# DLRM tower: one next-tile look-up moved into the opening sequence, per-table one-hot semaphores, and fewer keep-warm matmuls

A Trainium2 kernel in raw Bass, reviewed for correctness before it was run.

## The reference

~~~python
import numpy as np
import jax
import jax.numpy as jnp
def _softmax(x, axis=-1):
    return jax.nn.softmax(x, axis=axis)
def _gelu(x):
    return jax.nn.gelu(x, approximate=True)
def _silu(x):
    return jax.nn.silu(x)
def _sigmoid(x):
    return jax.nn.sigmoid(x)
def _layernorm(x, axis=-1, eps=1e-05):
    m = jnp.mean(x, axis=axis, keepdims=True)
    v = jnp.var(x, axis=axis, keepdims=True)
    return (x - m) / jnp.sqrt(v + eps)
def _scatter_add(tgt, idx, src, axis=0):
    return tgt.at[idx].add(src)
def _segment_sum(src, seg, n):
    return jax.ops.segment_sum(src, seg, n)
kernel_name = 'mk_dlrm_tower_d1_rec_r8_ae8f63'
def setup_inputs(seed: int=0):
    np.random.seed(seed)
    _w = jnp.asarray
    def _rec_inputs():
        import jax
        import jax.numpy as jnp
        _tk = jax.random.key(seed)
        dense_ctx = jax.random.normal(jax.random.fold_in(_tk, 190), (512, 16), jnp.float32)
        ids = jnp.stack([jax.random.randint(jax.random.fold_in(_tk, 200 + f), (512,), 0, v, jnp.int32) for f, v in enumerate([1000, 125000, 12500, 1000, 12500, 1250, 1000, 12500, 1250, 1000, 1250, 1250, 12500, 12500, 1000, 12500, 1250, 1000, 1250, 12500, 1000, 1000, 12500, 1000, 1000, 1000, 1000])], axis=1)
        tbl_0 = 0.05 * jax.random.normal(jax.random.fold_in(_tk, 500 + 0), (1000, 128), jnp.float32)
        tbl_1 = 0.05 * jax.random.normal(jax.random.fold_in(_tk, 500 + 1), (125000, 128), jnp.float32)
        tbl_2 = 0.05 * jax.random.normal(jax.random.fold_in(_tk, 500 + 2), (12500, 128), jnp.float32)
        tbl_3 = 0.05 * jax.random.normal(jax.random.fold_in(_tk, 500 + 3), (1000, 128), jnp.float32)
        tbl_4 = 0.05 * jax.random.normal(jax.random.fold_in(_tk, 500 + 4), (12500, 128), jnp.float32)
        tbl_5 = 0.05 * jax.random.normal(jax.random.fold_in(_tk, 500 + 5), (1250, 128), jnp.float32)
        tbl_6 = 0.05 * jax.random.normal(jax.random.fold_in(_tk, 500 + 6), (1000, 128), jnp.float32)
        tbl_7 = 0.05 * jax.random.normal(jax.random.fold_in(_tk, 500 + 7), (12500, 128), jnp.float32)
        tbl_8 = 0.05 * jax.random.normal(jax.random.fold_in(_tk, 500 + 8), (1250, 128), jnp.float32)
        tbl_9 = 0.05 * jax.random.normal(jax.random.fold_in(_tk, 500 + 9), (1000, 128), jnp.float32)
        tbl_10 = 0.05 * jax.random.normal(jax.random.fold_in(_tk, 500 + 10), (1250, 128), jnp.float32)
        tbl_11 = 0.05 * jax.random.normal(jax.random.fold_in(_tk, 500 + 11), (1250, 128), jnp.float32)
        tbl_12 = 0.05 * jax.random.normal(jax.random.fold_in(_tk, 500 + 12), (12500, 128), jnp.float32)
        tbl_13 = 0.05 * jax.random.normal(jax.random.fold_in(_tk, 500 + 13), (12500, 128), jnp.float32)
        tbl_14 = 0.05 * jax.random.normal(jax.random.fold_in(_tk, 500 + 14), (1000, 128), jnp.float32)
        tbl_15 = 0.05 * jax.random.normal(jax.random.fold_in(_tk, 500 + 15), (12500, 128), jnp.float32)
        tbl_16 = 0.05 * jax.random.normal(jax.random.fold_in(_tk, 500 + 16), (1250, 128), jnp.float32)
        tbl_17 = 0.05 * jax.random.normal(jax.random.fold_in(_tk, 500 + 17), (1000, 128), jnp.float32)
        tbl_18 = 0.05 * jax.random.normal(jax.random.fold_in(_tk, 500 + 18), (1250, 128), jnp.float32)
        tbl_19 = 0.05 * jax.random.normal(jax.random.fold_in(_tk, 500 + 19), (12500, 128), jnp.float32)
        tbl_20 = 0.05 * jax.random.normal(jax.random.fold_in(_tk, 500 + 20), (1000, 128), jnp.float32)
        tbl_21 = 0.05 * jax.random.normal(jax.random.fold_in(_tk, 500 + 21), (1000, 128), jnp.float32)
        tbl_22 = 0.05 * jax.random.normal(jax.random.fold_in(_tk, 500 + 22), (12500, 128), jnp.float32)
        tbl_23 = 0.05 * jax.random.normal(jax.random.fold_in(_tk, 500 + 23), (1000, 128), jnp.float32)
        tbl_24 = 0.05 * jax.random.normal(jax.random.fold_in(_tk, 500 + 24), (1000, 128), jnp.float32)
        tbl_25 = 0.05 * jax.random.normal(jax.random.fold_in(_tk, 500 + 25), (1000, 128), jnp.float32)
        tbl_26 = 0.05 * jax.random.normal(jax.random.fold_in(_tk, 500 + 26), (1000, 128), jnp.float32)
        _rk = jax.random.fold_in(_tk, 7)
        W_top1 = 0.0521996 * jax.random.normal(jax.random.fold_in(_tk, 801), (367, 512), jnp.float32)
        W_top2 = 0.0441942 * jax.random.normal(jax.random.fold_in(_tk, 802), (512, 256), jnp.float32)
        W_top3 = 0.0625 * jax.random.normal(jax.random.fold_in(_tk, 803), (256, 1), jnp.float32)
        b_top1 = jnp.zeros((512,), jnp.float32)
        b_top2 = jnp.zeros((256,), jnp.float32)
        return (dense_ctx, ids, tbl_0, tbl_1, tbl_2, tbl_3, tbl_4, tbl_5, tbl_6, tbl_7, tbl_8, tbl_9, tbl_10, tbl_11, tbl_12, tbl_13, tbl_14, tbl_15, tbl_16, tbl_17, tbl_18, tbl_19, tbl_20, tbl_21, tbl_22, tbl_23, tbl_24, tbl_25, tbl_26, W_top1, b_top1, W_top2, b_top2, W_top3)
    dense_ctx, ids, tbl_0, tbl_1, tbl_2, tbl_3, tbl_4, tbl_5, tbl_6, tbl_7, tbl_8, tbl_9, tbl_10, tbl_11, tbl_12, tbl_13, tbl_14, tbl_15, tbl_16, tbl_17, tbl_18, tbl_19, tbl_20, tbl_21, tbl_22, tbl_23, tbl_24, tbl_25, tbl_26, W_top1, b_top1, W_top2, b_top2, W_top3 = _rec_inputs()
    def _L0_rec_setup():
        import jax, jax.numpy as jnp
        import numpy as np
        B, F, D = (2048, 27, 128)
        _TRIL_I, _TRIL_J = np.tril_indices(F, k=-1)
        key = jax.random.key(seed)
        features = jax.random.normal(key, (B, F, D), dtype=jnp.float32)
        return {'features': features}
    _L0_rec_all = _L0_rec_setup()
    _L0_rec_in = {k: v for k, v in _L0_rec_all.items() if k in ()}
    del _L0_rec_all
    return {'dense_ctx': dense_ctx, 'ids': ids, 'tbl_0': tbl_0, 'tbl_1': tbl_1, 'tbl_2': tbl_2, 'tbl_3': tbl_3, 'tbl_4': tbl_4, 'tbl_5': tbl_5, 'tbl_6': tbl_6, 'tbl_7': tbl_7, 'tbl_8': tbl_8, 'tbl_9': tbl_9, 'tbl_10': tbl_10, 'tbl_11': tbl_11, 'tbl_12': tbl_12, 'tbl_13': tbl_13, 'tbl_14': tbl_14, 'tbl_15': tbl_15, 'tbl_16': tbl_16, 'tbl_17': tbl_17, 'tbl_18': tbl_18, 'tbl_19': tbl_19, 'tbl_20': tbl_20, 'tbl_21': tbl_21, 'tbl_22': tbl_22, 'tbl_23': tbl_23, 'tbl_24': tbl_24, 'tbl_25': tbl_25, 'tbl_26': tbl_26, 'W_top1': W_top1, 'b_top1': b_top1, 'W_top2': W_top2, 'b_top2': b_top2, 'W_top3': W_top3}
def reference(dense_ctx, ids, tbl_0, tbl_1, tbl_2, tbl_3, tbl_4, tbl_5, tbl_6, tbl_7, tbl_8, tbl_9, tbl_10, tbl_11, tbl_12, tbl_13, tbl_14, tbl_15, tbl_16, tbl_17, tbl_18, tbl_19, tbl_20, tbl_21, tbl_22, tbl_23, tbl_24, tbl_25, tbl_26, W_top1, b_top1, W_top2, b_top2, W_top3):
    import jax
    import jax.numpy as jnp
    def _L0_rec_ref(features):
        import jax, jax.numpy as jnp
        import numpy as np
        B, F, D = (2048, 27, 128)
        _TRIL_I, _TRIL_J = np.tril_indices(F, k=-1)
        xactions = jnp.einsum('bfd,bgd->bfg', features, features)
        activations = xactions[:, _TRIL_I, _TRIL_J]
        return activations
    e = jnp.stack([tbl_0[ids[:, 0]], tbl_1[ids[:, 1]], tbl_2[ids[:, 2]], tbl_3[ids[:, 3]], tbl_4[ids[:, 4]], tbl_5[ids[:, 5]], tbl_6[ids[:, 6]], tbl_7[ids[:, 7]], tbl_8[ids[:, 8]], tbl_9[ids[:, 9]], tbl_10[ids[:, 10]], tbl_11[ids[:, 11]], tbl_12[ids[:, 12]], tbl_13[ids[:, 13]], tbl_14[ids[:, 14]], tbl_15[ids[:, 15]], tbl_16[ids[:, 16]], tbl_17[ids[:, 17]], tbl_18[ids[:, 18]], tbl_19[ids[:, 19]], tbl_20[ids[:, 20]], tbl_21[ids[:, 21]], tbl_22[ids[:, 22]], tbl_23[ids[:, 23]], tbl_24[ids[:, 24]], tbl_25[ids[:, 25]], tbl_26[ids[:, 26]]], axis=1)
    z = _L0_rec_ref(e)
    z = z.reshape(z.shape[0], -1)
    h = jnp.concatenate([z, dense_ctx], axis=1)
    h = jnp.maximum(h @ W_top1 + b_top1, 0.0)
    h = jnp.maximum(h @ W_top2 + b_top2, 0.0)
    y = h @ W_top3
    return y
_drawn_inputs = setup_inputs
def setup_inputs(seed=0):
    import zlib
    import numpy as np
    out = dict(_drawn_inputs(seed))
    spreads = {'b_top1': (0.0, 0.1), 'b_top2': (0.0, 0.1)}
    factors = {}
    for name, (base, spread) in spreads.items():
        noise = np.random.default_rng([zlib.crc32(name.encode()), seed]).standard_normal(out[name].shape)
        drawn = base * np.exp(spread * noise) if base else spread * noise
        out[name] = jnp.asarray(drawn.astype(out[name].dtype))
    for name, factor in factors.items():
        out[name] = (out[name] * factor).astype(out[name].dtype)
    return out
~~~

## The kernel before

This version passed the check below.

~~~python
from contextlib import ExitStack
import concourse.bass as bass
from concourse import mybir
F32 = mybir.dt.float32
F16 = mybir.dt.float16
BF16 = mybir.dt.bfloat16
I32 = mybir.dt.int32
U32 = mybir.dt.uint32
ALU = mybir.AluOpType
ACT = mybir.ActivationFunctionType
P = 128
DMA = 16
FEATURES = 27
GROUP = 4
LOOKED_UP = [range(0, 9, 3), range(14, 20, 3)]
GATHERED = [range(1, 13, 3), range(2, 14, 3), range(9, 21, 3), range(13, 25, 3), range(23, 27), range(20, 22)]
FIRST = ["u0", "u1", "u2", "g0", "u3", "g1", "u4", "g2", "g3", "u5", "g4", "u6"]
LAST_LOOK_UP = 3
KEEP_WARM = 12
SIDE = FEATURES - 1
PER_BANK = 16
CHUNKS = 8
def pair_of(i):
    return i * (i - 1) // 2
def span(group):
    return slice(group[0], group[-1] + 1, group.step)
def build(nc, dense_ctx, ids, tables, W_top1, b_top1, W_top2, b_top2, W_top3, y):
    batch, n_dense = dense_ctx.shape
    d = tables[0].shape[1]
    n_in, n_h1 = W_top1.shape
    n_h2 = W_top2.shape[1]
    pairs = pair_of(FEATURES)
    tiles = batch // P
    k1 = [(k, min(P, n_in - k)) for k in range(0, n_in, P)]
    m1, m2 = n_h1 // P, n_h2 // P
    half1 = m1 // 2
    zt_cut = len(k1) - 1
    k_last = k1[-1][1]
    rounds = P // PER_BANK
    half_rounds = rounds // 2
    assert m2 == 2 and d == P and n_in == pairs + n_dense
    looked_groups = [*LOOKED_UP, GATHERED[-1]]
    looked = [f for group in looked_groups for f in group]
    gathered = [f for group in GATHERED for f in group]
    n_look = len(looked) - len(GATHERED[-1])
    assert sorted(looked[:n_look] + gathered) == list(range(FEATURES))
    rows = tables[looked[0]].shape[0]
    assert all(tables[f].shape[0] == rows for f in looked) and rows % CHUNKS == 0 and rows <= 2048
    V = rows // CHUNKS
    V16 = V // 16 * 16
    dve_banks = (len(GATHERED) + 1) // 2
    act_banks = len(GATHERED) // 2
    n_tables = len(looked)
    last_group = len(GATHERED) - 1
    group_of = [g for g, group in enumerate(looked_groups) for _ in group]
    place_of = [n for group in looked_groups for n in range(len(group))]
    with ExitStack() as ctx:
        def sb(name, shape, dt=F32):
            return ctx.enter_context(nc.sbuf_tensor(name, shape, dt))
        def ps(name, shape):
            return ctx.enter_context(nc.psum_tensor(name, shape, F32))
        def sem(name):
            return ctx.enter_context(nc.semaphore(name))
        ident = sb("ident", [P, P])
        ident16 = sb("ident16", [P, P], F16)
        vocab_col = sb("vocab_col", [V, CHUNKS], I32)
        vocab = sb("vocab", [V, CHUNKS, P], F16)
        ids_all = sb("ids_all", [P, tiles, FEATURES], I32)
        ids16 = sb("ids16", [P, n_tables, tiles], F16)
        ids_row = sb("ids_row", [V, n_tables, batch], F16)
        onehot = sb("onehot", [V, n_tables, CHUNKS, P], BF16)
        tbl = sb("tbl", [V, n_tables, CHUNKS, d])
        rest = sb("rest", [V, n_tables, CHUNKS, d])
        third = sb("third", [V, n_tables, CHUNKS, d], BF16)
        X = sb("X", [P, 2, len(gathered), d])
        ET = sb("ET", [P, P, FEATURES])
        G = sb("G", [SIDE, SIDE, P])
        Z = sb("Z", [P, n_in])
        ZT = sb("ZT", [P, len(k1), P])
        h1T = sb("h1T", [P, m1, P])
        h2T = sb("h2T", [P, m2, P])
        w1 = sb("w1", [P, len(k1), n_h1])
        w2 = sb("w2", [P, m1, n_h2])
        w3 = sb("w3", [P, m2])
        b1 = sb("b1", [P, m1])
        b2 = sb("b2", [P, m2])
        y_sb = sb("y_sb", [P, tiles])
        ps_x = [ps(f"ps_x{i}", [P, GROUP, P]) for i in range(2)]
        ps_l = [ps(f"ps_l{i}", [P, GROUP, P]) for i in range(2)]
        ps_g = [ps(f"ps_g{i}", [P, GROUP, P]) for i in range(2)]
        ps_m = [ps(f"ps_m{i}", [P, GROUP, P]) for i in range(2)]
        ps_z = ps_m[0][:, :, :].rearrange("p a b -> p (a b)")
        ps_zt = ps_m
        ps_h1 = ps_g
        ps_h2 = ps_m
        ps_y = ps_g[0]
        ps_look = [*ps_l, ps_x[last_group % 2]]
        ps_ids = [*ps_x, *ps_l, *ps_g, ps_m[0]]
        def high(x):
            return x.bitcast(BF16)[:, 1::2]
        ident_zero, ident_ready, ident16_ready = sem("ident_zero"), sem("ident_ready"), sem("ident16_ready")
        numbered, vocab_ready = sem("numbered"), sem("vocab_ready")
        ids_in, ids16_ready = sem("ids_in"), sem("ids16_ready")
        ids_spread = sem("ids_spread")
        row_ready = sem("row_ready")
        tbl_in = [sem(f"tbl_in{k}") for k in range(n_tables)]
        rest_ready, third_ready = sem("rest_ready"), sem("third_ready")
        onehot_ready = sem("onehot_ready")
        looked_up = [sem(f"looked_up{k}") for k in range(n_look)]
        x_in = [[sem(f"x_in{b}{g}") for g in range(len(GATHERED))] for b in range(2)]
        dense_in, w1_in, w2_in, small_in = sem("dense_in"), sem("w1_in"), sem("w2_in"), sem("small_in")
        turned = [sem(f"turned{g}") for g in range(len(GATHERED))]
        et_x = [sem("et_x_dve"), sem("et_x_act")]
        et_l = [sem("et_l_dve"), sem("et_l_act")]
        dots = sem("dots")
        g_dve, g_act = sem("g_dve"), sem("g_act")
        z_laid = sem("z_laid")
        z_kept = sem("z_kept")
        z_turned = sem("z_turned")
        zt_dve, zt_act = sem("zt_dve"), sem("zt_act")
        h1_done = sem("h1_done")
        h1_dve, h1_act = sem("h1_dve"), sem("h1_act")
        h2_done = sem("h2_done")
        h2_dve, h2_act = sem("h2_dve"), sem("h2_act")
        y_done, y_kept, y_out = sem("y_done"), sem("y_kept"), sem("y_out")
        dense_tiles = dense_ctx.rearrange("(p t) c -> t p c", t=tiles)
        block = ctx.enter_context(nc.Block())
        @block.sync
        def _(sp):
            sp.dma_start(ids_all[:, :, :], ids.rearrange("(p t) f -> p t f", t=tiles)).then_inc(ids_in, DMA)
            for k, f in enumerate(looked):
                table = tables[f].rearrange("(v c) d -> v (c d)", c=CHUNKS)
                to = tbl[:, k, :, :].rearrange("v c d -> v (c d)")
                sp.dma_start(to[0:V16, :], table[0:V16, :]).then_inc(tbl_in[k], DMA)
                sp.dma_start(to[V16:V, :], table[V16:V, :]).then_inc(tbl_in[k], DMA)
            sp.dma_start(Z[:, pairs:n_in], dense_tiles[0, :, :]).then_inc(dense_in, DMA)
            for c, (k, kn) in enumerate(k1):
                sp.dma_start(w1[0:kn, c, :], W_top1[k:k + kn, :]).then_inc(w1_in, DMA)
            sp.dma_start(w2[:, :, :], W_top2.rearrange("(c p) n -> p c n", p=P)).then_inc(w2_in, DMA)
            with sp.Fori(1, tiles) as t:
                sp.wait_ge(z_turned, t)
                sp.dma_start(Z[:, pairs:n_in], dense_tiles[t, :, :]).then_inc(dense_in, DMA)
            sp.wait_ge(y_kept, tiles)
            sp.dma_start(y.rearrange("(p t) o -> p (t o)", t=tiles), y_sb[:, :]).then_inc(y_out, DMA)
            sp.wait_ge(y_out, DMA)
        @block.gpsimd
        def _(pool):
            pool.memset(ident[:, :], 0.0).then_inc(ident_zero, 1)
            pool.iota(vocab_col[:, :], pattern=[[1, CHUNKS]], base=0, channel_multiplier=CHUNKS).then_inc(numbered, 1)
            pool.wait_ge(ident_zero, 1)
            pool.affine_select(out=ident[:, :], in_=ident[:, :], compare_op=ALU.not_equal, fill=1.0,
                               base=0, pattern=[[-1, P]], channel_multiplier=1).then_inc(ident_ready, 1)
            pool.wait_ge(ids_in, DMA)
            for t in range(tiles):
                q = 0
                for g, group in enumerate(GATHERED if t else GATHERED[:-1]):
                    if t >= 2:
                        pool.wait_ge(turned[g], t - 1)
                    for f in group:
                        pool.indirect_dma_start(
                            out=X[:, t % 2, q, :], out_offset=None, in_=tables[f][:, :],
                            in_offset=bass.IndirectOffsetOnAxis(ap=ids_all[:, t, f:f + 1].bitcast(U32), axis=0),
                        ).then_inc(x_in[t % 2][g], DMA)
                        q += 1
        @block.tensor
        def _(pe):
            def look_up(k, half, t):
                g, n = group_of[k], place_of[k]
                if half == 0:
                    if n == 0 and t:
                        pe.wait_ge(et_l[g], t)
                    if k == n_look:
                        pe.wait_ge(et_x[last_group % 2], last_group // 2)
                    if t == 0:
                        pe.wait_ge(third_ready, k + 1)
                    pe.wait_ge(onehot_ready, (n_tables + (t - 1) * n_look if t else 0) + k + 1)
                for c in range(half * CHUNKS // 2, (half + 1) * CHUNKS // 2):
                    for part, values in enumerate((high(tbl[:, k, c, :]), high(rest[:, k, c, :]), third[:, k, c, :])):
                        last = pe.matmul(ps_look[g][:, n, :], values, onehot[:, k, c, :],
                                         start=(c == 0 and part == 0), stop=(c == CHUNKS - 1 and part == 2))
                if half and k < n_look:
                    last.then_inc(looked_up[k], 1)
                elif half and k == n_tables - 1:
                    last.then_inc(turned[last_group], 1)
            def turn(g, t):
                group = GATHERED[g]
                q = sum(len(x) for x in GATHERED[:g])
                loads = t // 2 + 1 if t % 2 or g < last_group else t // 2
                pe.wait_ge(x_in[t % 2][g], loads * DMA * len(group))
                before = t * (dve_banks, act_banks)[g % 2] + g // 2
                if before:
                    pe.wait_ge(et_x[g % 2], before)
                for n in range(len(group)):
                    last = pe.transpose(ps_x[g % 2][:, n, :], X[:, t % 2, q + n, :], ident[:, :])
                last.then_inc(turned[g], 1)
            def products(t):
                todo = [(k, half) for k in range(n_look) for half in range(2)] if t + 1 < tiles else []
                def look_up_next():
                    if todo:
                        look_up(*todo.pop(0), t + 1)
                    elif t + 1 == tiles:
                        for _ in range(KEEP_WARM):
                            pe.matmul(ps_l[0][:, 0, :], ident16[:, :], ident16[:, :], start=True, stop=True)
                if todo:
                    look_up_next()
                pe.wait_ge(et_x[0], (t + 1) * dve_banks)
                pe.wait_ge(et_x[1], (t + 1) * act_banks)
                pe.wait_ge(et_l[0], t + 1)
                pe.wait_ge(et_l[1], t + 1)
                if t:
                    pe.wait_ge(y_kept, t)
                for r in range(rounds):
                    if r >= 2:
                        pe.wait_ge((g_dve, g_act)[r % 2], t * half_rounds + r // 2)
                    bank = ps_g[r % 2][:, :, :].rearrange("p a b -> p (a b)")
                    for n in range(PER_BANK):
                        p = r * PER_BANK + n
                        last = pe.matmul(bank[0:SIDE, n * SIDE:(n + 1) * SIDE], ET[:, p, 0:SIDE],
                                         ET[:, p, 1:FEATURES], start=True, stop=True)
                    last.then_inc(dots, 1)
                look_up_next()
                pe.wait_ge(g_dve, (t + 1) * half_rounds)
                pe.wait_ge(g_act, (t + 1) * half_rounds)
                for i in range(1, FEATURES):
                    last = pe.transpose(ps_z[:, pair_of(i):pair_of(i + 1)], G[0:i, i - 1, :], ident[0:i, 0:i])
                last.then_inc(z_laid, 1)
                look_up_next()
                pe.wait_ge(z_kept, t + 1)
                pe.wait_ge(dense_in, (t + 1) * DMA)
                for c, (k, kn) in enumerate(k1):
                    bank, slot = (ps_zt[0], c) if c < zt_cut else (ps_zt[1], 0)
                    last = pe.transpose(bank[0:kn, slot, :], Z[:, k:k + kn], ident[:, :])
                last.then_inc(z_turned, 1)
                look_up_next()
                pe.wait_ge(zt_dve, t + 1)
                pe.wait_ge(zt_act, t + 1)
                for m in range(m1):
                    for c, (k, kn) in enumerate(k1):
                        last = pe.matmul(ps_h1[1 - m // half1][:, m % half1, :], w1[0:kn, c, m * P:(m + 1) * P],
                                         ZT[0:kn, c, :], start=(c == 0), stop=(c == len(k1) - 1))
                    if m % half1 == half1 - 1:
                        last.then_inc(h1_done, 1)
                look_up_next()
                for half in range(2):
                    if half == 0:
                        pe.wait_ge(h1_act, (t + 1) * half1)
                    else:
                        pe.wait_ge(h1_dve, (t + 1) * half1)
                    for m in range(m2):
                        for c in range(half * half1, (half + 1) * half1):
                            last = pe.matmul(ps_h2[1 - m][:, 0, :], w2[:, c, m * P:(m + 1) * P], h1T[:, c, :],
                                             start=(c == 0), stop=(c == m1 - 1))
                        if half:
                            last.then_inc(h2_done, 1)
                look_up_next()
                pe.wait_ge(h2_act, t + 1)
                pe.wait_ge(h2_dve, t + 1)
                for c in range(m2):
                    last = pe.matmul(ps_y[:, 0, 0:1], h2T[:, c, :], w3[:, c:c + 1],
                                     start=(c == 0), stop=(c == m2 - 1))
                last.then_inc(y_done, 1)
                look_up_next()
                return todo
            pe.wait_ge(ident16_ready, 1)
            pe.wait_ge(ids16_ready, len(looked_groups))
            for k in range(n_tables):
                for t in range(tiles):
                    last = pe.matmul(ps_ids[k][0:V, t, :], ids16[:, k, t:t + 1].to_broadcast([P, V]), ident16[:, :],
                                     start=True, stop=True)
                last.then_inc(ids_spread, 1)
            pe.wait_ge(row_ready, n_tables)
            pe.wait_ge(ident_ready, 1)
            for step in FIRST:
                if step[0] == "u":
                    look_up(int(step[1:]), 0, 0)
                    look_up(int(step[1:]), 1, 0)
                else:
                    turn(int(step[1:]), 0)
            pe.wait_ge(w1_in, len(k1) * DMA)
            pe.wait_ge(w2_in, DMA)
            pe.wait_ge(small_in, 3 * DMA)
            left = products(0)
            for t in range(1, tiles):
                for g in range(len(GATHERED)):
                    turn(g, t)
                    share = -(-len(left) // (LAST_LOOK_UP - g + 1)) if 1 <= g <= LAST_LOOK_UP else 0
                    for _ in range(share):
                        look_up(*left.pop(0), t)
                left = products(t)
        def et_part(group, bank):
            return ET[:, :, span(group)].rearrange("d p f -> d f p"), bank[:, 0:len(group), :]
        def g_round(r):
            to = G[:, :, r * PER_BANK:(r + 1) * PER_BANK].rearrange("j i p -> j p i")
            bank = ps_g[r % 2][:, :, :].rearrange("p a b -> p (a b)")
            return to, bank[0:SIDE, 0:PER_BANK * SIDE].rearrange("j (p i) -> j p i", i=SIDE)
        @block.vector
        def _(dve):
            def make_onehot(k, t):
                shape = [V, CHUNKS, P]
                mine = ids_row[:, k, bass.ds(t * P, P)].unsqueeze(1).to_broadcast(shape)
                dve.tensor_tensor(onehot[:, k, :, :], mine, vocab[:, :, :], ALU.is_equal).then_inc(onehot_ready, 1)
            def cut(k):
                def flat(x):
                    return x[:, k, :, :].rearrange("v c d -> v (c d)")
                dve.wait_ge(tbl_in[k], 2 * DMA)
                dve.tensor_tensor(flat(rest), flat(tbl), high(flat(tbl)), ALU.subtract).then_inc(rest_ready, 1)
                dve.wait_ge(rest_ready, k + 1)
                dve.tensor_tensor(flat(third), flat(rest), high(flat(rest)), ALU.subtract).then_inc(third_ready, 1)
            def keep_looked_up(t):
                dve.wait_ge(looked_up[len(LOOKED_UP[0]) - 1], t + 1)
                dve.tensor_copy(*et_part(LOOKED_UP[0], ps_l[0])).then_inc(et_l[0], 1)
            def keep_gathered(g, t):
                dve.wait_ge(turned[g], t + 1)
                dve.tensor_copy(*et_part(GATHERED[g], ps_x[0])).then_inc(et_x[0], 1)
            def make_next_first(t):
                dve.wait_ge(looked_up[0], t + 1)
                make_onehot(0, t + 1)
            def products(t, more):
                for r in range(0, rounds, 2):
                    dve.wait_ge(dots, t * rounds + (r + 1))
                    dve.tensor_copy(*g_round(r)).then_inc(g_dve, 1)
                    if more:
                        for k in range(1 + (n_look - 1) * (r // 2) // half_rounds,
                                       1 + (n_look - 1) * (r // 2 + 1) // half_rounds):
                            dve.wait_ge(looked_up[k], t + 1)
                            make_onehot(k, t + 1)
                dve.wait_ge(z_laid, t + 1)
                dve.tensor_copy(Z[:, 0:pairs], ps_z[:, 0:pairs]).then_inc(z_kept, 1)
                dve.wait_ge(z_turned, t + 1)
                dve.tensor_copy(ZT[:, 0:zt_cut, :], ps_zt[0][:, 0:zt_cut, :]).then_inc(zt_dve, 1)
                dve.wait_ge(h1_done, t * 2 + 2)
                for m in range(half1, m1):
                    dve.tensor_scalar(h1T[:, m, :], ps_h1[0][:, m - half1, :], b1[:, m:m + 1], 0.0, ALU.add, ALU.max) \
                       .then_inc(h1_dve, 1)
                dve.wait_ge(h2_done, t * m2 + 2)
                dve.tensor_scalar(h2T[:, 1, :], ps_h2[0][:, 0, :], b2[:, 1:2], 0.0, ALU.add, ALU.max) \
                   .then_inc(h2_dve, 1)
                if more:
                    keep_looked_up(t + 1)
                dve.wait_ge(y_done, t + 1)
                dve.tensor_copy(y_sb[:, bass.ds(t, 1)], ps_y[:, 0, 0:1]).then_inc(y_kept, 1)
            dve.wait_ge(ids_in, DMA)
            k = 0
            for group in looked_groups:
                dve.tensor_copy(ids16[:, k:k + len(group), :],
                                ids_all[:, :, span(group)].rearrange("p t f -> p f t")).then_inc(ids16_ready, 1)
                k += len(group)
            dve.wait_ge(ident_ready, 1)
            dve.tensor_copy(ident16[:, :], ident[:, :]).then_inc(ident16_ready, 1)
            dve.wait_ge(vocab_ready, 1)
            for k in range(n_tables):
                cut(k)
                dve.wait_ge(row_ready, k + 1)
                make_onehot(k, 0)
            make_next_first(0)
            dve.wait_ge(small_in, 3 * DMA)
            products(0, True)
            with dve.Fori(1, tiles - 1) as t:
                keep_gathered(0, t)
                make_next_first(t)
                for g in range(2, len(GATHERED), 2):
                    keep_gathered(g, t)
                products(t, True)
            for g in range(0, len(GATHERED), 2):
                keep_gathered(g, tiles - 1)
            products(tiles - 1, False)
        @block.scalar
        def _(act):
            def keep_looked_up(g, t):
                act.wait_ge(looked_up[len(LOOKED_UP[0]) - 1 if g == 0 else n_look - 1], t + 1)
                act.copy(*et_part(LOOKED_UP[g], ps_l[g])).then_inc(et_l[g], 1)
            def keep_gathered(g, t):
                act.wait_ge(turned[g], t + 1)
                act.copy(*et_part(GATHERED[g], ps_x[g % 2])).then_inc(et_x[g % 2], 1)
            def products(t):
                for r in range(1, rounds, 2):
                    act.wait_ge(dots, t * rounds + (r + 1))
                    act.copy(*g_round(r)).then_inc(g_act, 1)
                act.wait_ge(z_turned, t + 1)
                act.copy(ZT[0:k_last, zt_cut, :], ps_zt[1][0:k_last, 0, :]).then_inc(zt_act, 1)
                act.wait_ge(h1_done, t * 2 + 1)
                for m in range(half1):
                    act.activation(h1T[:, m, :], ps_h1[1][:, m, :], ACT.Relu, bias=b1[:, m:m + 1]).then_inc(h1_act, 1)
                act.wait_ge(h2_done, t * m2 + 1)
                act.activation(h2T[:, 0, :], ps_h2[1][:, 0, :], ACT.Relu, bias=b2[:, 0:1]).then_inc(h2_act, 1)
            act.wait_ge(numbered, 1)
            act.copy(vocab[:, :, :], vocab_col[:, :].unsqueeze(2).to_broadcast([V, CHUNKS, P])).then_inc(vocab_ready, 1)
            for k in range(n_tables):
                act.wait_ge(ids_spread, k + 1)
                act.copy(ids_row[:, k, :].rearrange("v (t p) -> v t p", p=P), ps_ids[k][0:V, :, :]) \
                   .then_inc(row_ready, 1)
            with nc.allow_non_contiguous_dma(reason="biases and W_top3, one value per partition"):
                act.dma_start(b1[:, :], b_top1.rearrange("(m p) -> p m", p=P)).then_inc(small_in, DMA)
                act.dma_start(b2[:, :], b_top2.rearrange("(m p) -> p m", p=P)).then_inc(small_in, DMA)
                act.dma_start(w3[:, :], W_top3.rearrange("(m p) o -> p (m o)", p=P)).then_inc(small_in, DMA)
            for step in FIRST:
                n = int(step[1:])
                if step[0] == "g":
                    keep_gathered(n, 0)
                elif n == n_tables - 1:
                    keep_gathered(last_group, 0)
                elif n < n_look and place_of[n] == len(LOOKED_UP[group_of[n]]) - 1:
                    keep_looked_up(group_of[n], 0)
            act.wait_ge(small_in, 3 * DMA)
            products(0)
            with act.Fori(1, tiles) as t:
                for g in range(1, len(GATHERED), 2):
                    keep_gathered(g, t)
                    if g == LAST_LOOK_UP:
                        keep_looked_up(1, t)
                products(t)
def kernel(**inputs):
    import numpy as np
    import concourse.bacc as bacc
    from concourse import mybir
    from concourse.bass_utils import run_bass_kernel_spmd
    nc = bacc.Bacc("TRN2", target_bir_lowering=False, num_devices=1)
    arrays, aps = {}, {}
    for name, value in inputs.items():
        value = np.ascontiguousarray(value)
        arrays[f"in_{name}"] = value
        aps[name] = nc.dram_tensor(f"in_{name}", value.shape, mybir.dt.from_np(value.dtype),
                                   kind="ExternalInput").ap()
    batch = inputs["ids"].shape[0]
    y = nc.dram_tensor("out_y", (batch, 1), mybir.dt.float32, kind="ExternalOutput").ap()
    tables = [aps[f"tbl_{f}"] for f in range(FEATURES)]
    build(nc, aps["dense_ctx"], aps["ids"], tables, aps["W_top1"], aps["b_top1"], aps["W_top2"], aps["b_top2"],
          aps["W_top3"], y)
    result = run_bass_kernel_spmd(nc, [arrays], core_ids=[0])
    return result.results[0]["out_y"]
~~~

## The change

The opening of the first tile leaves TensorE waiting for the last one-hot, so a new step "n0" in `FIRST` runs table 0's look-up for tile 1 in that gap. VectorE now walks `FIRST` as well, making table 0's next one-hot between tables 5 and 6. Because one-hots are then no longer made in table order, each table gets its own `onehot_ready[k]`, counted per tile. The keep-warm matmuls of the last tile are confined to three long waits through `fill_wait`, with ten in each.

~~~diff
--- before.py
+++ after.py
@@ -13,11 +13,11 @@
 FEATURES = 27
 GROUP = 4
 LOOKED_UP = [range(0, 9, 3), range(14, 20, 3)]
 GATHERED = [range(1, 13, 3), range(2, 14, 3), range(9, 21, 3), range(13, 25, 3), range(23, 27), range(20, 22)]
-FIRST = ["u0", "u1", "u2", "g0", "u3", "g1", "u4", "g2", "g3", "u5", "g4", "u6"]
+FIRST = ["u0", "u1", "u2", "g0", "u3", "g1", "u4", "g2", "g3", "u5", "g4", "n0", "u6"]
 LAST_LOOK_UP = 3
-KEEP_WARM = 12
+KEEP_WARM = 10
 SIDE = FEATURES - 1
 PER_BANK = 16
 CHUNKS = 8
 def pair_of(i):
@@ -104,9 +104,9 @@
         ids_spread = sem("ids_spread")
         row_ready = sem("row_ready")
         tbl_in = [sem(f"tbl_in{k}") for k in range(n_tables)]
         rest_ready, third_ready = sem("rest_ready"), sem("third_ready")
-        onehot_ready = sem("onehot_ready")
+        onehot_ready = [sem(f"onehot_ready{k}") for k in range(n_tables)]
         looked_up = [sem(f"looked_up{k}") for k in range(n_look)]
         x_in = [[sem(f"x_in{b}{g}") for g in range(len(GATHERED))] for b in range(2)]
         dense_in, w1_in, w2_in, small_in = sem("dense_in"), sem("w1_in"), sem("w2_in"), sem("small_in")
         turned = [sem(f"turned{g}") for g in range(len(GATHERED))]
@@ -172,9 +172,9 @@
                     if k == n_look:
                         pe.wait_ge(et_x[last_group % 2], last_group // 2)
                     if t == 0:
                         pe.wait_ge(third_ready, k + 1)
-                    pe.wait_ge(onehot_ready, (n_tables + (t - 1) * n_look if t else 0) + k + 1)
+                    pe.wait_ge(onehot_ready[k], t + 1)
                 for c in range(half * CHUNKS // 2, (half + 1) * CHUNKS // 2):
                     for part, values in enumerate((high(tbl[:, k, c, :]), high(rest[:, k, c, :]), third[:, k, c, :])):
                         last = pe.matmul(ps_look[g][:, n, :], values, onehot[:, k, c, :],
                                          start=(c == 0 and part == 0), stop=(c == CHUNKS - 1 and part == 2))
@@ -193,17 +193,19 @@
                 for n in range(len(group)):
                     last = pe.transpose(ps_x[g % 2][:, n, :], X[:, t % 2, q + n, :], ident[:, :])
                 last.then_inc(turned[g], 1)
             def products(t):
-                todo = [(k, half) for k in range(n_look) for half in range(2)] if t + 1 < tiles else []
+                ahead = sum(step[0] == "n" for step in FIRST) if t == 0 else 0
+                todo = [(k, half) for k in range(ahead, n_look) for half in range(2)] if t + 1 < tiles else []
                 def look_up_next():
                     if todo:
                         look_up(*todo.pop(0), t + 1)
-                    elif t + 1 == tiles:
+                def fill_wait():
+                    look_up_next()
+                    if t + 1 == tiles:
                         for _ in range(KEEP_WARM):
                             pe.matmul(ps_l[0][:, 0, :], ident16[:, :], ident16[:, :], start=True, stop=True)
-                if todo:
-                    look_up_next()
+                look_up_next()
                 pe.wait_ge(et_x[0], (t + 1) * dve_banks)
                 pe.wait_ge(et_x[1], (t + 1) * act_banks)
                 pe.wait_ge(et_l[0], t + 1)
                 pe.wait_ge(et_l[1], t + 1)
@@ -217,22 +219,22 @@
                         p = r * PER_BANK + n
                         last = pe.matmul(bank[0:SIDE, n * SIDE:(n + 1) * SIDE], ET[:, p, 0:SIDE],
                                          ET[:, p, 1:FEATURES], start=True, stop=True)
                     last.then_inc(dots, 1)
-                look_up_next()
+                fill_wait()
                 pe.wait_ge(g_dve, (t + 1) * half_rounds)
                 pe.wait_ge(g_act, (t + 1) * half_rounds)
                 for i in range(1, FEATURES):
                     last = pe.transpose(ps_z[:, pair_of(i):pair_of(i + 1)], G[0:i, i - 1, :], ident[0:i, 0:i])
                 last.then_inc(z_laid, 1)
-                look_up_next()
+                fill_wait()
                 pe.wait_ge(z_kept, t + 1)
                 pe.wait_ge(dense_in, (t + 1) * DMA)
                 for c, (k, kn) in enumerate(k1):
                     bank, slot = (ps_zt[0], c) if c < zt_cut else (ps_zt[1], 0)
                     last = pe.transpose(bank[0:kn, slot, :], Z[:, k:k + kn], ident[:, :])
                 last.then_inc(z_turned, 1)
-                look_up_next()
+                fill_wait()
                 pe.wait_ge(zt_dve, t + 1)
                 pe.wait_ge(zt_act, t + 1)
                 for m in range(m1):
                     for c, (k, kn) in enumerate(k1):
@@ -273,8 +275,11 @@
             for step in FIRST:
                 if step[0] == "u":
                     look_up(int(step[1:]), 0, 0)
                     look_up(int(step[1:]), 1, 0)
+                elif step[0] == "n":
+                    look_up(int(step[1:]), 0, 1)
+                    look_up(int(step[1:]), 1, 1)
                 else:
                     turn(int(step[1:]), 0)
             pe.wait_ge(w1_in, len(k1) * DMA)
             pe.wait_ge(w2_in, DMA)
@@ -297,9 +302,9 @@
         def _(dve):
             def make_onehot(k, t):
                 shape = [V, CHUNKS, P]
                 mine = ids_row[:, k, bass.ds(t * P, P)].unsqueeze(1).to_broadcast(shape)
-                dve.tensor_tensor(onehot[:, k, :, :], mine, vocab[:, :, :], ALU.is_equal).then_inc(onehot_ready, 1)
+                dve.tensor_tensor(onehot[:, k, :, :], mine, vocab[:, :, :], ALU.is_equal).then_inc(onehot_ready[k], 1)
             def cut(k):
                 def flat(x):
                     return x[:, k, :, :].rearrange("v c d -> v (c d)")
                 dve.wait_ge(tbl_in[k], 2 * DMA)
@@ -347,13 +352,16 @@
                 k += len(group)
             dve.wait_ge(ident_ready, 1)
             dve.tensor_copy(ident16[:, :], ident[:, :]).then_inc(ident16_ready, 1)
             dve.wait_ge(vocab_ready, 1)
-            for k in range(n_tables):
-                cut(k)
-                dve.wait_ge(row_ready, k + 1)
-                make_onehot(k, 0)
-            make_next_first(0)
+            for step in FIRST:
+                k = int(step[1:])
+                if step[0] == "u":
+                    cut(k)
+                    dve.wait_ge(row_ready, k + 1)
+                    make_onehot(k, 0)
+                elif step == "n0":
+                    make_next_first(0)
             dve.wait_ge(small_in, 3 * DMA)
             products(0, True)
             with dve.Fori(1, tiles - 1) as t:
                 keep_gathered(0, t)
~~~

## The check

The check is the build for the chip, then a run in the instruction-level simulator with its race detector on. The run must end, and the outputs must be finite and agree with the reference within bounds. The ways it can end:

A. it passes
B. a data race: two accesses to the same memory (SBUF, PSUM or DRAM) that nothing orders, a PSUM bank conflict among them
C. a semaphore race: a wait that different increments can meet, or an increment or clear that is not ordered with a wait and can change what the wait sees
D. deadlock or hang: instructions wait on each other for ever, whether the build finds the cycle, the simulator stops, or the run times out
E. NaN or inf turns up in an output or on the way
F. wrong values: finite, but they differ from the reference by more than the check allows
G. a read of memory that was never written or still holds another tile's data, or an access out of bounds
H. the build refuses the kernel: no space, an operand or instruction that the hardware rules do not allow, or a check of the builder such as low-precision accumulation
I. the chip stops the program with an error

## The review, before the run

The constants are `tiles = 4`, `n_look = 5`, `n_tables = 7`, `rounds = 8` and `half_rounds = 4`. Tables 0 to 2 share `ps_l[0]`, tables 3 and 4 use `ps_l[1]`, and tables 5 and 6 use `ps_x[1]`.

**Opening sequence**
- VectorE makes u0 to u5, then `make_next_first(0)`, then u6. `cut` still runs in table order, so the `k + 1` waits on `rest_ready` and `third_ready` hold.
- At n0 VectorE waits for `looked_up[0] >= 1`, which TensorE gives at u0. The one-hot of table 0 is rewritten only after its reader has finished.
- TensorE's `look_up(0, 0, 1)` waits for `et_l[0] >= 1`. ScalarE gives it after reading `ps_l[0]` at step u2, so the bank is free.
- It then waits for `onehot_ready[0] >= 2`, which VectorE's n0 supplies. Table 6's one-hot follows and TensorE's u6 comes after n0, so there is no cycle here.
- ScalarE parses "n0" as n = 0. That is not 6, and `place_of[0]` is 0 rather than 2, so the step does nothing.
- Accumulation in `ps_l[0]` for n0 completes before another group starts in that bank.

**Semaphores**
- `onehot_ready[k]` for k < 5 rises once per tile, and the wait `t + 1` matches. Tables 5 and 6 get one increment and one wait for 1.
- The second increment for a table follows `looked_up[k]`, so no wait can be met by the wrong increment.
- The total is 73 semaphores, within the 256 on the core, of which some are reserved.

**Last tile**
- `todo` is empty, and `fill_wait` writes `ps_l[0]` only after TensorE has waited for `et_l[0] >= t + 1`. This is safe, and the results are never read.

**Start of `products(0)`: the place that deserves the least trust**
- With `ahead = 1`, `todo` begins at `(1, 0)` instead of `(0, 0)`. The bare `look_up_next()` still stands before the dot-product rounds, so TensorE's first call is now `look_up(1, 0, 1)`.
- Table 1 has place 1, so there is no `et_l` wait. TensorE goes to `pe.wait_ge(onehot_ready[k], t + 1)` with k = 1 and t = 1, which needs `onehot_ready[1] >= 2`.
- The first increment came from u1. The second can come only from `make_onehot(1, 1)`. The n0 step makes table 0's one-hot alone.
- In VectorE's `products(0, True)`, r = 0 gives `range(1, 2)`, so table 1 is handled there. It sits after `dve.wait_ge(dots, t * rounds + (r + 1))`, which is `dots >= 1`, and after that round's copy.
- `dots` is incremented only in TensorE's round loop, which lies behind the blocked look-up in the same instruction stream.
- TensorE therefore waits for VectorE's table 1 one-hot, and VectorE waits for TensorE's first round. No other engine raises either semaphore.
- ScalarE then stops at `dots >= 2` and SyncE at `z_turned >= 1`. GpSimd stops in tile 3 at `turned[0] >= 2`. All five streams block.

The old code was safe because its first item was `(0, 0)`, whose one-hot came from `make_next_first(0)` before `products`. Table 1 was reached only after the rounds. In later tiles `ahead` is 0 and that order still holds.

**Numerics and shapes**
- Operands, splits and dtypes are unchanged. Nothing before the block reads unwritten memory or leaves a pair of accesses unordered.

Chances: A 2%, B 2%, C 1%, D 92%, E 0.5%, F 1%, G 0.5%, H 0.5%, I 0.5%.

Forecast: D.

## The result

The version deadlocked.

~~~text
DeadlockException: Deadlock detected!
simulate(): machine quiescent with 49 timeline(s) still parked — deadlock:
  core 0 I-1982: parked on SemWait { wait: SyncWait { sync_type: semaphore, id: 156, ant_name: Some("dots"), wait_mode: sem_ge_imm, wait_value: Some(1), wait_reg: None }, receive_overhead_ns: 7 }
  core 0 I-1984: parked on DeviceAcquire { device: Engine { engine: DVE, component: WAIT_STAGE }, role: OTHER, parts: DeviceParts { mask: 65535, mode: 0 } }
  core 0 I-1986: parked on DeviceAcquire { device: Engine { engine: DVE, component: WAIT_STAGE }, role: OTHER, parts: DeviceParts { mask: 65535, mode: 0 } }
  core 0 I-1988: parked on DeviceAcquire { device: Engine { engine: DVE, component: WAIT_STAGE }, role: OTHER, parts: DeviceParts { mask: 65535, mode: 0 } }
  core 0 I-1990: parked on DeviceAcquire { device: Engine { engine: DVE, component: WAIT_STAGE }, role: OTHER, parts: DeviceParts { mask: 65535, mode: 0 } }
  core 0 I-1992: parked on DeviceAcquire { device: Engine { engine: DVE, component: WAIT_STAGE }, role: OTHER, parts: DeviceParts { mask: 65535, mode: 0 } }
  core 0 I-1994: parked on DeviceAcquire { device: Engine { engine: DVE, component: WAIT_STAGE }, role: OTHER, parts: DeviceParts { mask: 65535, mode: 0 } }
  core 0 I-1996: parked on DeviceAcquire { device: Engine { engine: DVE, component: WAIT_STAGE }, role: OTHER, parts: DeviceParts { mask: 65535, mode: 0 } }
  core 0 I-1998: parked on DeviceAcquire { device: Engine { engine: DVE, component: WAIT_STAGE }, role: OTHER, parts: DeviceParts { mask: 65535, mode: 0 } }
  core 0 I-2005: parked on DeviceAcquire { device: Engine { engine: DVE, component: ISSUE_QUEUE }, role: OTHER, parts: DeviceParts { mask: 65535, mode: 0 } }
  core 0 I-2170: parked on SemWait { wait: SyncWait { sync_type: semaphore, id: 156, ant_name: Some("dots"), wait_mode: sem_ge_imm, wait_value: Some(2), wait_reg: None }, receive_overhead_ns: 8 }
  core 0 I-2172: parked on DeviceAcquire { device: Engine { engine: Activation, component: WAIT_STAGE }, role: OTHER, parts: DeviceParts { mask: 65535, mode: 0 } }
  core 0 I-2174: parked on DeviceAcquire { device: Engine { engine: Activation, component: WAIT_STAGE }, role: OTHER, parts: DeviceParts { mask: 65535, mode: 0 } }
  core 0 I-2176: parked on DeviceAcquire { device: Engine { engine: Activation, component: WAIT_STAGE }, role: OTHER, parts: DeviceParts { mask: 65535, mode: 0 } }
  core 0 I-2178: parked on DeviceAcquire { device: Engine { engine: Activation, component: WAIT_STAGE }, role: OTHER, 
~~~

## The repair

A later version passed the same check. Against the failing version:

~~~diff
--- before.py
+++ after.py
@@ -204,7 +204,8 @@
                     if t + 1 == tiles:
                         for _ in range(KEEP_WARM):
                             pe.matmul(ps_l[0][:, 0, :], ident16[:, :], ident16[:, :], start=True, stop=True)
-                look_up_next()
+                if not ahead:
+                    look_up_next()
                 pe.wait_ge(et_x[0], (t + 1) * dve_banks)
                 pe.wait_ge(et_x[1], (t + 1) * act_banks)
                 pe.wait_ge(et_l[0], t + 1)
~~~

## Why

**The lines.** The change sets `ahead = sum(step[0] == "n" for step in FIRST) if t == 0 else 0`, which is 1 for tile 0 because `FIRST` holds "n0". The list `todo` then starts at `(1, 0)`, where it used to start at `(0, 0)`. The first call of `look_up_next()`, ahead of the dot-product rounds, was kept.

**TensorE, in code order.** The stream of `products(0)` runs first `look_up_next()`, then the `et_x` and `et_l` waits, then the eight rounds that each end in `last.then_inc(dots, 1)`. The first call is `look_up(1, 0, 1)`. It meets `pe.wait_ge(onehot_ready[k], t + 1)` with k = 1 and t = 1, so it needs `onehot_ready[1] >= 2`.

**VectorE, in code order.** The opening walk raises `onehot_ready[1]` once, at u1. The step "n0" calls `make_next_first(0)`, which makes the one-hot of table 0 only. Then comes `products(0, True)`. Its first round, r = 0, runs `dve.wait_ge(dots, t * rounds + (r + 1))`, which is `dots >= 1`, then the copy out of `ps_g`. Only then comes the one-hot of the tables in `range(1 + 4 * 0 // 4, 1 + 4 * 1 // 4)`, which is table 1.

So TensorE waits, ahead of its first `dots` increment, for a one-hot that VectorE makes after its first `dots` wait. Neither increment can happen. No other engine raises `dots` or `onehot_ready[1]`.

**The message.** The dump shows one wait on `dots` for value 1, followed by entries queued on DVE. That is VectorE's r = 0. A second wait on `dots` for value 2, followed by entries queued on Activation, is ScalarE's r = 1. Value 1 was never reached, so no round had finished.

**Why the earlier version ran.** Its first item was `(0, 0)`, whose one-hot came from `make_next_first(0)` before VectorE entered `products`. The half `(0, 1)` came after the rounds, and table 1 later still.

**The repair.** `if not ahead:` in front of the first `look_up_next()` is the whole change. In tile 0 the call is skipped, and `(1, 0)` is taken by the first `fill_wait()`, after all rounds. By then VectorE's r = 0 can have run. Its own wait there, `looked_up[1] >= 1`, was met by u1. In later tiles that still have look-ups, `ahead` is 0 and the first item is again `(0, 0)`, ready from `make_next_first(t)`.

This cures the cycle and does not merely silence the check, because the wait now stands behind the increments it depends on. Six calls remain in tile 0 for eight halves. The two left over are taken in tile 1 through `share`, at g = 1 and g = 2.

**Lines without a part in it.** The split of `onehot_ready` did not make the hang. The old formula would ask for 7 + 0 + 1 + 1 = 9 increments, and VectorE would have made 8 (not run). `KEEP_WARM = 10` and the matmuls in `fill_wait` act only in the last tile. VectorE's walk over `FIRST` is sound, and the repair keeps it.

**Not settled.** The dump is cut off, and no entry for TensorE is printed. That it stood at `onehot_ready[1]` follows from the code and from the repair, not from a quoted line.

## On a chip

It would hang on a chip too: the two waits are in the engines' own instruction streams and no other increment can meet them. The Trainium skill's page "Debugging Trainium Hangs" lists an unsatisfiable set of semaphore waits among the causes of a hang, which the runtime ends by its timeout. No chip run is shown.

## The review in hindsight

The forecast was right, and for the right reason. The deciding step was to take the first item of the shortened list and evaluate its wait: "which needs `onehot_ready[1] >= 2`", then to look for the second increment and find it behind `dots >= 1` in VectorE's `products(0, True)`.

The review also evaluated the `range` for r = 0 instead of trusting that one-hots are made early, and compared this with the old order, in which `(0, 0)` came first. Its statement that ScalarE stops at `dots >= 2` is borne out by the dump. The places it gives for SyncE and GpSimd follow from the code but lie outside the printed text.

The new waits in the opening sequence were cleared by numbers as well, and the repair leaves those lines alone. No real flaw shows.

## What to carry to other kernels

When work is moved forward out of a list that several call sites consume, the later items move up by as many call sites as items were taken out (two here, the two halves of table 0). For each call site, take the item it now gets, evaluate its wait, and find the increment in the producer's stream. If the producer makes that increment only after a wait on something the consumer issues later, the two engines stop for ever. A step added to an opening sequence needs this check in the steady part behind it as much as in the opening itself.
